# A change to a kernel

A Trainium2 kernel in raw Bass for eight cores. Each change is traced through the code before it is run; then its result is given, and at the end why.

## The inputs

The reference program's inputs, by name, type and shape, before any split over the cores:

~~~text
L0_attn_x: float32 [8, 4096, 1024]
L0_attn_conv_weight: float32 [1024, 1, 4]
L0_attn_conv_bias: float32 [1024]
L0_attn_Wr_w: float32 [1024, 1024]
L0_attn_Wr_b: float32 [1024]
L0_attn_Wi_w: float32 [1024, 1024]
L0_attn_Wi_b: float32 [1024]
L0_attn_log_a: float32 [1024]
L0_attn_out_w: float32 [1024, 1024]
L0_attn_norm_w: float32 [1024]
L0_ffn_W_r: float32 [1024, 1024]
L0_ffn_W_k: float32 [1024, 1024]
L0_ffn_W_v: float32 [1024, 1024]
L0_ffn_mu_r: float32 [1024]
L0_ffn_mu_k: float32 [1024]
~~~

## The kernel

This version passes the check below. Parts that the changes do not touch are left out, as marked.

~~~python
import numpy as np
from contextlib import ExitStack
import concourse.bass as bass
import concourse.mybir as mybir
from concourse.bass_utils import run_bass_kernel_spmd
F32 = mybir.dt.float32
BF16 = mybir.dt.bfloat16
AF = mybir.ActivationFunctionType
ALU = mybir.AluOpType
D = 1024
TOK = 4096
CH = 512
NCH = TOK // CH
KC = D // 128
SUB = CH // 128
LAST = NCH - 1
G = 64
R = 128 // G
NSET = KC // R
HALO = 16
LN_EPS = 1e-5
WARM = 64
RMS_EPS = 1e-6
LOG_CLIP = float(np.log(np.float32(1e-7)))
WNAMES = ("wr", "wi", "ow", "fr", "fk", "fv")
V_LOGA, V_WRB, V_WIB, V_CB, V_MUR, V_MUK, V_TAP = 0, 8, 16, 24, 32, 40, 48
NV = 80
SEMS = (
    "vecs", "nwl",
    "lx0", "lx1", "lx2", "lx3",
    "sto",
    "lQ0", "lQ1", "lQ2", "lQ3",
    "sty0", "sty1", "sty2", "sty3",
    "w_wr0", "w_wr1", "w_wi0", "w_wi1", "w_ow", "w_fr", "w_fk", "w_fva", "w_fvb",
    "g_set", "v_set", "a_set",
    "pt1", "pc", "pr", "pi", "po", "pk", "pf", "pv",
    "ev1", "sgr", "sgi", "xc", "es", "eg", "sqrt", "hb", "oe", "sqo", "sqq",
    "sx", "rl", "sgf", "sv", "n4",
    "bn", "bna", "ln1", "cl", "us", "dl", "uc", "t", "mn", "u", "hs", "hc", "q",
    "x2", "n3", "dd", "xkm", "xk", "xrm", "xr", "fh", "ka", "v", "y",
    "gst", "rs1", "hl1", "kq", "rs3", "rs4",
) + tuple("lX%d%d" % (b, s) for b in range(3) for s in range(4)) + (
    "tr10", "tr11", "tr12", "tr13", "tr30", "tr31", "tr32", "tr33")
def build_nc():
    nc = bass.Bass("TRN2", target_bir_lowering=False)
    x_h = nc.dram_tensor("x", [TOK, D], F32, kind="ExternalInput")
    y_h = nc.dram_tensor("y", [TOK, D], F32, kind="ExternalOutput")
    w_h = {n: nc.dram_tensor(n, [D, D], F32, kind="ExternalInput") for n in WNAMES}
    vecs_h = nc.dram_tensor("vecs", [128, NV], F32, kind="ExternalInput")
    normw_h = nc.dram_tensor("normw", [D], F32, kind="ExternalInput")
    with ExitStack() as st:
        def sb(name, shape, dt):
            return st.enter_context(nc.sbuf_tensor(name, shape, dt))
        S = {n: st.enter_context(nc.semaphore(n)) for n in SEMS}
        w_a = sb("w_a", [128, KC, D], BF16)
        w_b = sb("w_b", [128, KC, D], BF16)
        w_c = sb("w_c", [128, KC, D], BF16)
        wsb = {"wr": w_a, "wi": w_b, "ow": w_c, "fk": w_a, "fr": w_b}
        ident = sb("ident", [128, 128], BF16)
        identg = sb("identg", [128, G], BF16)
# ... lines 61 to 70 left out
        NT = TOK // 128
# ... lines 72 to 91 left out
        gb = sb("gb", [128, KC, CH], F32)
        ob = sb("ob", [128, SUB, D], F32)
        qt = [sb("qt%d" % i, [128, D], F32) for i in range(SUB)]
        ln1 = sb("ln1", [128, SUB, D], BF16)
        ln1F = sb("ln1F", [128, KC, HALO + CH], BF16)
        xc = sb("xc", [128, KC, CH], BF16)
        r16 = sb("r16", [128, KC, CH], BF16)
        tb = sb("tb", [128, KC, CH], BF16)
        dq = sb("dq", [128, KC, CH], BF16)
        hb = sb("hb", [128, KC, CH], BF16)
        ubt = bass.AP(ub, 0, [[KC * (CH + 1), 128], [D, SUB], [1, D]])
        gbt = bass.AP(gb, 0, [[KC * CH, 128], [D, SUB], [1, D]])
        X = [xin[:, :, :], ubt, gbt]
        vout = ob
        n3 = ln1
        dF = bass.AP(ln1, 0, [[SUB * D, 128], [CH, KC], [1, CH]])
        fF = ln1F
        xk, ka = xc, dq
        xr_of = (r16, hb)
        rf = bass.AP(w_c, 0, [[KC * D, 128], [1, KC * D]]).bitcast(F32)
        fva = bass.AP(diag, 0, [[32 * 128, 128], [D, 4], [1, D]])
        fvb = bass.AP(tb, 0, [[KC * CH, 128], [D, 4], [1, D]])
        PS = st.enter_context(nc.psum_tensor("PS", [128, 8 * 512], F32))
        def bank(b):
            return PS[:, b * 512:(b + 1) * 512]
        def tbank(s):
            return PS[:, s * 512:(s + 1) * 512].bitcast(BF16)
        def pair(b):
            return PS[:, b * 512:(b + 2) * 512]
        def rows(h, c, s=None):
            if s is None:
                return h[c * CH:(c + 1) * CH, :].rearrange("(s p) d -> p s d", p=128)
            return h[c * CH + s * 128:c * CH + (s + 1) * 128, :]
        def col(base, m):
            return vecs[:, base + m:base + m + 1]
        class Once:
            def __init__(self, eng):
                self.eng, self.passed = eng, {}
            def wait_ge(self, name, n):
                if n > self.passed.get(name, 0):
                    self.eng.wait_ge(S[name], n)
                    self.passed[name] = n
        def sync_program(sp):
            on = Once(sp)
            def load_x(c, s):
                sp.dma_start(xin[:, s, :], rows(x_h, c, s)).then_inc(S["lx%d" % s], 16)
            def store_o(c):
                on.wait_ge("oe", SUB * (c + 1))
                sp.dma_start(rows(y_h, c), ob[:, :, :]).then_inc(S["sto"], 16)
            def transpose_t1(c):
                for s in range(SUB):
                    on.wait_ge("ln1", SUB * c + s + 1)
                    on.wait_ge("pc", 8 * c)
                    on.wait_ge("hl1", c)
                    sp.dma_start_transpose(ln1F[:, :, HALO + s * 128:HALO + (s + 1) * 128], ln1[:, s, :]
                                           ).then_inc(S["tr1%d" % s], 16)
            def transpose_t3(c):
                for s in range(SUB):
                    on.wait_ge("n3", SUB * c + s + 1)
                    if c >= 1:
                        on.wait_ge("fh", c)
                    else:
                        on.wait_ge("hl1", NCH)
                    sp.dma_start_transpose(fF[:, :, HALO + s * 128:HALO + (s + 1) * 128], n3[:, s, :]
                                           ).then_inc(S["tr3%d" % s], 16)
            def load_q(c):
                for s in range(SUB):
                    if c >= 1:
                        on.wait_ge("x2", SUB * (c - 1) + s + 1)
                    on.wait_ge("sto", 16 * (c + 1))
                    sp.dma_start(qt[s][:, :], rows(y_h, c, s)).then_inc(S["lQ%d" % s], 16)
            def load_X(c, s):
                sp.dma_start(X[c % 3][:, s, :], rows(x_h, c, s)).then_inc(S["lX%d%d" % (c % 3, s)], 16)
            sp.dma_start(vecs[:, :], vecs_h[:, :]).then_inc(S["vecs"], 16)
            for s in range(SUB):
                load_x(0, s)
            for s in range(SUB):
                on.wait_ge("ln1", s + 1)
                load_x(1, s)
            sp.dma_start(nw[:, :], bass.AP(normw_h, 0, [[0, 128], [1, D]])).then_inc(S["nwl"], 16)
            for c in range(NCH):
                if c < LAST:
                    transpose_t1(c + 1)
                else:
                    transpose_t3(0)
                if c == 0:
                    for s in range(SUB):
                        load_x(2, s)
                if c + 3 < NCH:
                    for s in range(SUB):
                        on.wait_ge("ln1", SUB * (c + 2) + s + 1)
                        load_x(c + 3, s)
                if c == 2:
                    load_q(0)
                if c == 5:
                    for s in range(SUB):
                        on.wait_ge("ln1", SUB * LAST + s + 1)
                        load_X(0, s)
                if c == 6:
                    load_q(1)
                if c >= 1:
                    store_o(c - 1)
            on.wait_ge("sqrt", 2 * NCH)
            for s in range(SUB):
                load_X(1, s)
            on.wait_ge("hb", 2 * NCH)
            for s in range(SUB):
                load_X(2, s)
            load_q(2)
            transpose_t3(1)
            store_o(LAST)
            load_q(3)
            for c in range(1, NCH + 1):
                if c < LAST:
                    transpose_t3(c + 1)
                for s in range(SUB):
                    on.wait_ge("y", SUB * (c - 1) + s + 1)
                    sp.dma_start(rows(y_h, c - 1, s), vout[:, s, :]).then_inc(S["sty%d" % s], 16)
                    if c + 2 < NCH:
                        load_X(c + 2, s)
# ... lines 212 to 215 left out
        def gpsimd_program(g):
            on = Once(g)
            step = [0]
            def tt(out, a, b, op):
                if step[0]:
                    on.wait_ge("gst", step[0])
                step[0] += 1
                g.tensor_tensor(out, a, b, op).then_inc(S["gst"], 1)
            def end(out, a, b, op, sem):
                on.wait_ge("gst", step[0])
                g.tensor_tensor(out, a, b, op).then_inc(S[sem], 1)
            def ts(out, a, mul, add):
                if step[0]:
                    on.wait_ge("gst", step[0])
                step[0] += 1
                g.tensor_scalar(out, a, mul, add, ALU.mult, ALU.add).then_inc(S["gst"], 1)
            def ln1_rstd(c, pair):
                on.wait_ge("bna", SUB * c + 2 * pair + 2)
                i = SUB * c + 2 * pair
                ts(tmp[:, 0, i:i + 2], mv[:, i:i + 2, 1], 1.0, LN_EPS)
                end(rs1[:, i:i + 2], tmp[:, 0, i:i + 2], mhalf[:, 0:2], ALU.pow, "rs1")
            def halo(c):
                on.wait_ge("pc", 8 * c)
                g.tensor_copy(ln1F[:, :, HALO - 3:HALO], ln1F[:, :, HALO + CH - 3:HALO + CH]).then_inc(S["hl1"], 1)
            def q_scale(c):
# ... lines 241 to 248 left out
                tt(tmp[:, 6, i:n], tmp[:, 5, i:n], tmp[:, 4, i:n], ALU.subtract)
                tt(tmp[:, 7, i:n], tmp[:, 6, i:n], tmp[:, 1, i:n], ALU.add)
                tt(kk_[:, i:n], tmp[:, 7, i:n], mhalf[:, 0:SUB], ALU.pow)
                end(kmq[:, i:n], kk_[:, i:n], tmp[:, 3, i:n], ALU.mult, "kq")
            def ln3_rstd(c):
                i, n = SUB * c, SUB * (c + 1)
                on.wait_ge("x2", SUB * (c + 1))
                on.wait_ge("sx", SUB * (c + 1))
                ts(tmp[:, 0, i:n], sx1[:, i:n], -1.0 / D, 0.0)
                tt(tmp[:, 1, i:n], tmp[:, 0, i:n], tmp[:, 0, i:n], ALU.mult)
                ts(tmp[:, 2, i:n], sx2[:, i:n], 1.0 / D, LN_EPS)
                tt(tmp[:, 3, i:n], tmp[:, 2, i:n], tmp[:, 1, i:n], ALU.subtract)
                tt(rs3[:, i:n], tmp[:, 3, i:n], mhalf[:, 0:SUB], ALU.pow)
                end(nb3[:, i:n], tmp[:, 0, i:n], rs3[:, i:n], ALU.mult, "rs3")
            def ln4_rstd(c, s):
# ... lines 264 to 266 left out
                on.wait_ge("sv", SUB * c + s + 1)
                tt(tmp[:, 0, i:n], va[:, i:n, 0], va[:, i:n, 1], ALU.add)
                ts(tmp[:, 1, i:n], tmp[:, 0, i:n], -1.0 / D, 0.0)
                tt(tmp[:, 2, i:n], tmp[:, 1, i:n], tmp[:, 1, i:n], ALU.mult)
                ts(tmp[:, 3, i:n], vq[:, i:n], 1.0 / D, LN_EPS)
                tt(tmp[:, 4, i:n], tmp[:, 3, i:n], tmp[:, 2, i:n], ALU.subtract)
                tt(rs4[:, i:n], tmp[:, 4, i:n], mhalf[:, 0:1], ALU.pow)
                tt(tmp[:, 5, i:n], tmp[:, 1, i:n], rs4[:, i:n], ALU.mult)
                end(nb4[:, i:n], tmp[:, 5, i:n], kmq[:, i:n], ALU.subtract, "rs4")
            def weight(name, sem, lo=0, hi=D):
                g.dma_start(wsb[name][:, :, lo:hi],
                            w_h[name][:, lo:hi].rearrange("(k p) d -> p k d", p=128)
                            ).then_inc(S[sem], 16)
            def weight_fv(dst, k, sem):
                g.dma_start(dst, w_h["fv"][k * 128:(k + 4) * 128, :].rearrange("(k p) d -> p k d", p=128)
                            ).then_inc(S[sem], 16)
            g.iota(ob[:, 0, 0:128], [[1, 128]], channel_multiplier=-1,
                   allow_small_or_imprecise_dtypes=True).then_inc(S["g_set"], 1)
            for i, v in enumerate(constvals):
                g.memset(cdb[:, i:i + 1], float(v))
            g.memset(mhalf[:, :], -0.5)
            g.memset(ln1F[:, :, HALO - 3:HALO], 0.0)
            g.memset(ub[:, :, 0:1], 0.0)
            g.memset(hcar[:, :], 0.0).then_inc(S["g_set"], 1)
            on.wait_ge("lx1", 16)
            weight("wr", "w_wr0", 0, 512)
            on.wait_ge("g_set", 2)
            ln1_rstd(0, 0)
            weight("wr", "w_wr1", 512, D)
            ln1_rstd(0, 1)
            weight("wi", "w_wi0", 0, 512)
            weight("wi", "w_wi1", 512, D)
            for c in range(NCH):
                if c == 0:
                    ln1_rstd(1, 0)
                    ln1_rstd(1, 1)
                if c + 1 < NCH:
                    halo(c + 1)
                if c == 0:
                    on.wait_ge("tr13", 16)
                    weight("ow", "w_ow")
                if c + 2 < NCH:
                    ln1_rstd(c + 2, 0)
                    ln1_rstd(c + 2, 1)
                if c == LAST - 1:
                    q_scale(0)
                    ln3_rstd(0)
                if c == LAST:
                    on.wait_ge("pc", 8 * NCH)
                    g.memset(fF[:, :, HALO - 1:HALO], 0.0).then_inc(S["hl1"], 1)
                    on.wait_ge("pr", 8 * NCH)
                    weight("fk", "w_fk")
                    weight_fv(fva, 0, "w_fva")
                    on.wait_ge("pi", 8 * NCH)
                    weight("fr", "w_fr")
                    q_scale(1)
                    on.wait_ge("hs", 8 * NCH)
                    weight_fv(fvb, 4, "w_fvb")
            ln3_rstd(1)
            for c in range(NCH):
                if c >= 1:
                    ln4_rstd(c - 1, 2)
                    ln4_rstd(c - 1, 3)
                if c + 2 < NCH:
                    q_scale(c + 2)
                ln4_rstd(c, 0)
                ln4_rstd(c, 1)
                if c + 2 < NCH:
                    ln3_rstd(c + 2)
            ln4_rstd(LAST, 2)
            ln4_rstd(LAST, 3)
        def tensor_program(pe):
            on = Once(pe)
            def gate(c, name, sem, m):
                for k in range(KC):
                    mm = pe.matmul(bank(m), wsb[name][:, k, m * 128:(m + 1) * 128], xc[:, k, :],
                                   start=(k == 0), stop=(k == KC - 1))
                mm.then_inc(S[sem], 1)
            def conv(p, lo, n, last):
                for tap in range(4):
                    at = HALO - 3 + tap + lo
                    for j in range(R):
                        for i in range(R):
                            m = R * p + j
                            mm = pe.matmul(PS[G * j:G * j + G, (R * p + i) * 512 + lo:(R * p + i) * 512 + lo + n],
                                           diag[G * i:G * i + G, m * 4 + tap, 0:G],
                                           ln1F[G * i:G * i + G, m, at:at + n],
                                           start=(tap == 0), stop=(tap == 3))
                            if last and tap == 3 and j == R - 1:
                                mm.then_inc(S["pc"], 1)
            def transposed(name, c):
                for s in range(SUB):
                    on.wait_ge("%s%d" % (name, s), 16 * c)
            def token_group(act, rhs, sem, j):
                s, half = j // 2, j % 2
                for k in range(KC):
                    mm = pe.matmul(bank(j), act[:, k, s * 128:(s + 1) * 128],
                                   rhs(k)[:, half * 512:(half + 1) * 512],
                                   start=(k == 0), stop=(k == KC - 1))
                mm.then_inc(S[sem], 1)
            def ow(k):
                return w_c[:, k, :]
            def fr(k):
                return w_b[:, k, :]
            def fv(k):
                return fva[:, k, :] if k < 4 else fvb[:, k - 4, :]
            on.wait_ge("v_set", 1)
            for _ in range(WARM):
                pe.matmul(bank(5)[:, 0:128], ident[:, :], ident[:, :], start=True, stop=True)
            def transpose_first(s):
                on.wait_ge("ln1", s + 1)
                if s >= 2:
                    on.wait_ge("ev1", s - 1)
                for j in range(KC):
                    mm = pe.transpose(tbank(6 + s % 2)[:, j * 128:(j + 1) * 128],
                                      ln1[:, s, j * 128:(j + 1) * 128], ident[:, :])
                mm.then_inc(S["pt1"], 1)
            transpose_first(0)
            transpose_first(1)
            on.wait_ge("a_set", 1 + 22)
            on.wait_ge("v_set", 12)
            on.wait_ge("ev1", 2)
            for p in range(NSET - 1):
                conv(p, 0, 256, False)
            transpose_first(2)
            transpose_first(3)
            on.wait_ge("ev1", 4)
            for p in range(NSET - 1):
                conv(p, 256, 256, True)
            conv(NSET - 1, 0, 256, False)
            conv(NSET - 1, 256, 256, True)
            for c in range(NCH):
                on.wait_ge("xc", 8 * (c + 1))
                for m in range(KC):
                    on.wait_ge("w_wr%d" % (m // 4), 16)
                    if c >= 2:
                        on.wait_ge("oe", SUB * (c - 2) + m // 2 + 1)
                    gate(c, "wr", "pr", m)
                for m in range(KC):
                    on.wait_ge("w_wi%d" % (m // 4), 16)
                    on.wait_ge("sgr", 8 * c + m + 1)
                    gate(c, "wi", "pi", m)
                if c < LAST:
                    transposed("tr1", c + 1)
                    for p in range(NSET):
                        on.wait_ge("sgi", 8 * c + R * (p + 1))
                        conv(p, 0, CH, True)
                if c >= 1:
                    on.wait_ge("w_ow", 16)
                    on.wait_ge("hb", 2 * c)
                    for j in range(8):
                        if c < LAST:
                            on.wait_ge("xc", 8 * (c + 1) + j + 1)
                        else:
                            on.wait_ge("sgi", 8 * c + j + 1)
                        token_group(hb, ow, "po", j)
            for c in range(NCH):
                on.wait_ge("w_fk", 16)
                on.wait_ge("xk", c + 1)
                for m in range(KC):
                    if c == 0:
                        on.wait_ge("oe", SUB * (LAST - 1) + m // 2 + 1)
                    else:
                        on.wait_ge("v", 8 * (c - 1) + m + 1)
                    for k in range(KC):
                        mm = pe.matmul(bank(m), wsb["fk"][:, k, m * 128:(m + 1) * 128], xk[:, k, :],
                                       start=(k == 0), stop=(k == KC - 1))
                    mm.then_inc(S["pk"], 1)
                if c == 0:
                    on.wait_ge("hb", 2 * NCH)
                    for j in range(8):
                        on.wait_ge("rl", j // 2 + 1)
                        token_group(hb, ow, "po", j)
                on.wait_ge("w_fr", 16)
                on.wait_ge("xr", c + 1)
                for j in range(8):
                    if c == 0:
                        on.wait_ge("oe", SUB * LAST + j // 2 + 1)
                    else:
                        on.wait_ge("rl", 4 * c + j // 2 + 1)
                    token_group(xr_of[c % 2], fr, "pf", j)
                on.wait_ge("w_fva", 16)
                on.wait_ge("w_fvb", 16)
                on.wait_ge("ka", 2 * (c + 1))
                for j in range(8):
                    on.wait_ge("sgf", 4 * c + j // 2 + 1)
                    token_group(ka, fv, "pv", j)
        def scalar_program(a):
            on = Once(a)
            junk_of = {"n": 0, 0: None, 1: None}
            def square(src, acc, sem, n):
                i = junk_of["n"] % 2
                if junk_of[i]:
                    on.wait_ge(*junk_of[i])
                junk_of[i] = (sem, n)
                junk_of["n"] += 1
                a.activation(junk[i][:, 0:src.free_size()], src, AF.Square, bias=0.0, scale=1.0,
                             accum_out=acc).then_inc(S[sem], 1)
            def sig_r(c, m):
                on.wait_ge("pr", 8 * c + m + 1)
                if c >= 1:
                    on.wait_ge("us", 8 * c)
                    on.wait_ge("es", 8 * c)
                a.activation(r16[:, m, :], bank(m), AF.Sigmoid, bias=col(V_WRB, m), scale=1.0
                             ).then_inc(S["sgr"], 1)
            def sig_i(c, m):
                on.wait_ge("pi", 8 * c + m + 1)
                if c >= 1:
                    on.wait_ge("hs", 8 * c)
                a.activation(tb[:, m, :], bank(m), AF.Sigmoid, bias=col(V_WIB, m), scale=1.0
                             ).then_inc(S["sgi"], 1)
            def evict_xc(c, m):
                on.wait_ge("pc", 8 * c + m + 1)
                if c >= 1:
                    on.wait_ge("pi", 8 * c)
                    on.wait_ge("t", 2 * (c - 1) + m // 4 + 1)
                a.activation(xc[:, m, :], bank(m), AF.Identity, bias=col(V_CB, m), scale=1.0
                             ).then_inc(S["xc"], 1)
            def exp_s(c, m):
                on.wait_ge("uc", 2 * c + m // 4 + 1)
                a.activation(ub[:, m, 1:CH + 1], r16[:, m, :], AF.Exp, bias=0.0,
                             scale=lcol[:, 1, m:m + 1]).then_inc(S["es"], 1)
            def exp_g(c, m):
                on.wait_ge("dl", 2 * c + m // 4 + 1)
                if c >= 1:
                    on.wait_ge("hb", 2 * c)
                    on.wait_ge("hc", c)
                a.activation(gb[:, m, :], dq[:, m, :], AF.Exp, bias=0.0,
                             scale=lcol[:, 0, m:m + 1]).then_inc(S["eg"], 1)
            def sqrt(c, hf):
                on.wait_ge("mn", 2 * c + hf + 1)
                on.wait_ge("eg", 8 * (c + 1))
                fs = slice(4 * hf, 4 * hf + 4)
                a.activation(dq[:, fs, :], ub[:, fs, 1:CH + 1], AF.Sqrt, bias=1.0, scale=-1.0
                             ).then_inc(S["sqrt"], 1)
            def cast_h(c, hf):
                on.wait_ge("hs", 8 * c + 4 * hf + 4)
                if c >= 1:
                    on.wait_ge("po", 8 * c)
                a.activation(hb[:, 4 * hf:4 * hf + 4, :], gb[:, 4 * hf:4 * hf + 4, :], AF.Copy,
                             bias=0.0, scale=1.0).then_inc(S["hb"], 1)
            def evict_o(c, s):
                on.wait_ge("po", 8 * c + 2 * s + 2)
                if c >= 1:
                    on.wait_ge("sto", 16 * c)
                a.activation(ob[:, s, :], pair(2 * s), AF.Copy, bias=0.0, scale=1.0
                             ).then_inc(S["oe"], 1)
            def square_o(c, s):
                i = SUB * c + s
                on.wait_ge("lQ%d" % s, 16 * (c + 1))
                square(qt[s][:, :], so[:, i:i + 1], "sqo", i + 1)
            def square_q(c, s):
                i = SUB * c + s
                on.wait_ge("q", i + 1)
                square(qt[s][:, :], qq[:, i:i + 1], "sqq", i + 1)
            def square_x2(c, s):
                i = SUB * c + s
                on.wait_ge("x2", i + 1)
                square(X[c % 3][:, s, :], sx2[:, i:i + 1], "sx", i + 1)
            def relu(c, h):
                on.wait_ge("pk", 8 * c + 2 * h + 2)
                if c >= 1:
                    on.wait_ge("pv", 8 * c)
                else:
                    on.wait_ge("u", 2 * NCH)
                a.activation(ka[:, 2 * h:2 * h + 2, :], pair(2 * h), AF.Relu, bias=0.0, scale=1.0
                             ).then_inc(S["rl"], 1)
            def sig_f(c, s):
                on.wait_ge("pf", 8 * c + 2 * s + 2)
                if c >= 1:
                    on.wait_ge("v", 8 * (c - 1) + 2 * s + 2)
                else:
                    on.wait_ge("po", 8 * NCH)
                a.activation(rf[:, s * D:(s + 1) * D], pair(2 * s), AF.Sigmoid, bias=0.0, scale=1.0
                             ).then_inc(S["sgf"], 1)
            def square_v(c, s):
                i = SUB * c + s
                on.wait_ge("v", 8 * c + 2 * s + 2)
                square(vout[:, s, :], vq[:, i:i + 1], "sv", i + 1)
            def norm4(c, s):
                i = SUB * c + s
                on.wait_ge("rs4", i + 1)
                a.activation(vout[:, s, :], vout[:, s, :], AF.Identity, bias=nb4[:, i:i + 1],
                             scale=rs4[:, i:i + 1]).then_inc(S["n4"], 1)
            on.wait_ge("g_set", 2)
            on.wait_ge("vecs", 16)
            a.activation(lcol[:, 2, :], vecs[:, V_LOGA:V_LOGA + KC], AF.Sigmoid, bias=0.0, scale=1.0
                         ).then_inc(S["a_set"], 1)
            on.wait_ge("v_set", 128 // G)
            for n in range(22):
                a.activation(diag[:, n, 0:G], identg[:, :], AF.Copy, bias=0.0,
                             scale=vecs[:, V_TAP + n:V_TAP + n + 1]).then_inc(S["a_set"], 1)
            on.wait_ge("a_set", 1)
            a.activation(lcol[:, 3, :], lcol[:, 2, :], AF.Ln, bias=0.0, scale=1.0
                         ).then_inc(S["a_set"], 1)
            for s in range(SUB):
                on.wait_ge("pt1", s + 1)
                a.activation(ln1F[:, 0:KC, HALO + s * 128:HALO + (s + 1) * 128], tbank(6 + s % 2), AF.Copy,
                             bias=0.0, scale=1.0).then_inc(S["ev1"], 1)
            for m in range(KC):
                evict_xc(0, m)
            for c in range(NCH):
                if c >= 1:
                    for hf in range(2):
                        sqrt(c - 1, hf)
                for m in range(KC):
                    sig_r(c, m)
                for m in range(KC):
                    if m == 4 and c >= 1:
                        for hf in range(2):
                            cast_h(c - 1, hf)
                    if m == 6:
                        for s in range(SUB):
                            if c == 3:
                                square_o(0, s)
                            elif c == 5:
                                square_q(0, s)
                    sig_i(c, m)
                    if m == 3 and c == 0:
                        for n in range(4):
                            exp_s(0, n)
                        for n in range(4):
                            exp_g(0, n)
                if c == 0:
                    for m in range(KC):
                        evict_xc(1, m)
                    for m in range(4, KC):
                        exp_s(0, m)
                    for m in range(4, KC):
                        exp_g(0, m)
                elif c < LAST:
# ... lines 598 to 604 left out
                    for s in range(SUB):
                        if c == LAST - 1:
                            evict_o(c - 1, s)
                            square_x2(0, s)
                        else:
                            exp_g(c, 2 * s)
                            exp_g(c, 2 * s + 1)
                            evict_o(c - 1, s)
                    if c == LAST - 1:
                        for m in range(KC):
                            exp_g(c, m)
                else:
                    square_o(1, 0)
                    square_o(1, 1)
# ... lines 619 to 634 left out
            for c in range(NCH):
                if c == 0:
# ... lines 637 to 663 left out
                    square_q(2, 3)
                else:
                    if c + 2 < NCH:
                        square_o(c + 2, 0)
# ... lines 668 to 700 left out
        def vector_program(v):
            on = Once(v)
            def ln1_stats(c, s):
                i = SUB * c + s
                on.wait_ge("lx%d" % s, 16 * (c + 1))
                for half in range(2):
                    v.bn_stats(bnst[:, i, 6 * half:6 * half + 6],
                               xin[:, s, half * 512:(half + 1) * 512]).then_inc(S["bn"], 1)
                on.wait_ge("bn", 2 * i + 2)
                v.bn_aggr(mv[:, i, :], bnst[:, i, :]).then_inc(S["bna"], 1)
            def ln1_norm(c, s):
                i = SUB * c + s
                on.wait_ge("rs1", 2 * c + s // 2 + 1)
                on.wait_ge("bna", i + 1)
                if c == 1:
                    on.wait_ge("pt1", s + 1)
                elif c >= 2:
                    on.wait_ge("tr1%d" % s, 16 * (c - 1))
                v.tensor_scalar(ln1[:, s, :], xin[:, s, :], mv[:, i, 0:1], rs1[:, i:i + 1],
                                ALU.subtract, ALU.mult).then_inc(S["ln1"], 1)
            def scan_r(c, m):
                on.wait_ge("sgr", 8 * c + m + 1)
                v.tensor_single_scalar(r16[:, m, :], r16[:, m, :], lcol[:, 2, m:m + 1], ALU.min
                                       ).then_inc(S["cl"], 1)
                on.wait_ge("cl", 8 * c + m + 1)
                if c >= 1:
                    on.wait_ge("uc", 2 * c)
                    on.wait_ge("sqrt", 2 * c)
                v.tensor_tensor_scan(ub[:, m, 1:CH + 1], r16[:, m, :],
                                     bass.AP(lcol, 3 * KC + m, [[4 * KC, 128], [0, CH]]),
                                     ub[:, m, 0:1], ALU.add, ALU.min).then_inc(S["us"], 1)
            def steps(c, hf):
                on.wait_ge("us", 8 * c + 4 * hf + 4)
                if c >= 1:
                    on.wait_ge("u", 2 * c)
                v.tensor_tensor(dq[:, 4 * hf:4 * hf + 4, :], ub[:, 4 * hf:4 * hf + 4, 1:CH + 1],
                                ub[:, 4 * hf:4 * hf + 4, 0:CH], ALU.subtract).then_inc(S["dl"], 1)
            def carry_r(c, hf):
                on.wait_ge("dl", 2 * c + hf + 1)
                v.tensor_copy(ub[:, 4 * hf:4 * hf + 4, 0], ub[:, 4 * hf:4 * hf + 4, CH]
                              ).then_inc(S["uc"], 1)
            def mul_t(c, hf):
                on.wait_ge("sgi", 8 * c + 4 * hf + 4)
                v.tensor_tensor(tb[:, 4 * hf:4 * hf + 4, :], tb[:, 4 * hf:4 * hf + 4, :],
                                xc[:, 4 * hf:4 * hf + 4, :], ALU.mult).then_inc(S["t"], 1)
            def min_s(c, hf):
                on.wait_ge("es", 8 * c + 4 * hf + 4)
                v.tensor_single_scalar(ub[:, 4 * hf:4 * hf + 4, 1:CH + 1],
                                       ub[:, 4 * hf:4 * hf + 4, 1:CH + 1], 1.0 - 1e-6, ALU.min
                                       ).then_inc(S["mn"], 1)
            def mul_u(c, hf):
                on.wait_ge("sqrt", 2 * c + hf + 1)
                on.wait_ge("t", 2 * c + hf + 1)
                fs = slice(4 * hf, 4 * hf + 4)
                v.tensor_tensor(tb[:, fs, :], tb[:, fs, :],
                                dq[:, fs, :], ALU.mult).then_inc(S["u"], 1)
            def scan_h(c, m):
                on.wait_ge("u", 2 * c + m // 4 + 1)
                on.wait_ge("eg", 8 * c + m + 1)
                if c >= 1:
                    on.wait_ge("hc", c)
                v.tensor_tensor_scan(gb[:, m, :], gb[:, m, :], tb[:, m, :], hcar[:, m:m + 1],
                                     ALU.mult, ALU.add).then_inc(S["hs"], 1)
            def carry_h(c):
                on.wait_ge("hs", 8 * (c + 1))
                v.tensor_copy(hcar[:, :], gb[:, :, CH - 1]).then_inc(S["hc"], 1)
            def mul_q(c, s):
                i = SUB * c + s
                on.wait_ge("sqo", i + 1)
                on.wait_ge("nwl", 16)
                v.scalar_tensor_tensor(qt[s][:, :], qt[s][:, :], 1.0, nw[:, :], ALU.mult, ALU.mult,
                                       accum_out=qa[:, i:i + 1]).then_inc(S["q"], 1)
            def add_x2(c, s):
                i = SUB * c + s
                xt = X[c % 3][:, s, :]
                on.wait_ge("lX%d%d" % (c % 3, s), 16 * (c // 3 + 1))
                on.wait_ge("sqq", i + 1)
                on.wait_ge("kq", c + 1)
                v.scalar_tensor_tensor(xt, qt[s][:, :], kk_[:, i:i + 1], xt, ALU.mult, ALU.add,
                                       accum_out=sx1[:, i:i + 1]).then_inc(S["x2"], 1)
            def norm3(c, s):
                i = SUB * c + s
                on.wait_ge("rs3", c + 1)
                on.wait_ge("sx", i + 1)
                if c >= 1:
                    on.wait_ge("tr3%d" % s, 16 * c)
                    on.wait_ge("xkm", 8 * c)
                    on.wait_ge("xrm", 8 * c)
                else:
                    on.wait_ge("tr1%d" % s, 16 * (NCH - 1))
                v.tensor_scalar(n3[:, s, :], X[c % 3][:, s, :], rs3[:, i:i + 1], nb3[:, i:i + 1],
                                ALU.mult, ALU.add).then_inc(S["n3"], 1)
            def shift_diff(c):
                for s in range(SUB):
                    on.wait_ge("tr3%d" % s, 16 * (c + 1))
                if c >= 1:
                    on.wait_ge("fh", c)
                v.tensor_tensor(dF, fF[:, :, HALO:HALO + CH], fF[:, :, HALO - 1:HALO + CH - 1], ALU.subtract
                                ).then_inc(S["dd"], 1)
                on.wait_ge("dd", c + 1)
            def mix(c, out, vec, mul_sem, sem):
                for m in range(KC):
                    v.tensor_single_scalar(out[:, m, :], dF[:, m, :], col(vec, m), ALU.mult
                                           ).then_inc(S[mul_sem], 1)
                on.wait_ge(mul_sem, 8 * (c + 1))
                v.tensor_tensor(out[:, :, :], out[:, :, :], fF[:, :, HALO - 1:HALO + CH - 1], ALU.add
                                ).then_inc(S[sem], 1)
            def mix_k(c):
                if c >= 1:
                    on.wait_ge("pk", 8 * c)
                else:
                    on.wait_ge("t", 2 * NCH)
                    on.wait_ge("pi", 8 * NCH)
                mix(c, xk, V_MUK, "xkm", "xk")
            def mix_r(c):
                if c >= 2:
                    on.wait_ge("pf", 8 * (c - 1))
                elif c == 1:
                    on.wait_ge("po", 8 * NCH)
                else:
                    on.wait_ge("us", 8 * NCH)
                    on.wait_ge("es", 8 * NCH)
                mix(c, xr_of[c % 2], V_MUR, "xrm", "xr")
            def halo_f(c):
                on.wait_ge("xk", c + 1)
                on.wait_ge("xr", c + 1)
                v.tensor_copy(fF[:, :, HALO - 1], fF[:, :, HALO + CH - 1]).then_inc(S["fh"], 1)
            def square_k(c, hf):
                on.wait_ge("rl", 4 * c + 2 * hf + 2)
                v.tensor_tensor(ka[:, 4 * hf:4 * hf + 4, :], ka[:, 4 * hf:4 * hf + 4, :],
                                ka[:, 4 * hf:4 * hf + 4, :], ALU.mult).then_inc(S["ka"], 1)
            def evict_v(c, j):
# ... lines 833 to 837 left out
                if c >= 1:
                    on.wait_ge("sty%d" % s, 16 * c)
                else:
                    on.wait_ge("sto", 16 * NCH)
                v.scalar_tensor_tensor(vout[:, s, cols], bank(j), 1.0,
                                       rf[:, s * D + half * 512:s * D + (half + 1) * 512],
                                       ALU.mult, ALU.mult, accum_out=va[:, i, half:half + 1]
                                       ).then_inc(S["v"], 1)
            def add_y(c, s):
                on.wait_ge("n4", SUB * c + s + 1)
                v.tensor_tensor(vout[:, s, :], vout[:, s, :], X[c % 3][:, s, :], ALU.add
                                ).then_inc(S["y"], 1)
            on.wait_ge("g_set", 1)
            v.tensor_single_scalar(ident[:, :], ob[:, 0, 0:128], 0.0, ALU.is_equal
                                   ).then_inc(S["v_set"], 1)
            on.wait_ge("v_set", 1)
            v.tensor_tensor(identg[:, :], ident[:, 0:64], ident[:, 64:128], ALU.add
                            ).then_inc(S["v_set"], 1)
            on.wait_ge("v_set", 2)
            on.wait_ge("vecs", 16)
            for n in range(22, 32):
                v.tensor_single_scalar(diag[:, n, 0:G], identg[:, :], vecs[:, V_TAP + n:V_TAP + n + 1],
                                       ALU.mult).then_inc(S["v_set"], 1)
            for s in range(SUB):
                ln1_stats(0, s)
                if s % 2 == 1:
                    ln1_norm(0, s - 1)
                    ln1_norm(0, s)
            on.wait_ge("a_set", 24)
            v.tensor_single_scalar(lcol[:, 0, :], lcol[:, 3, :], 8.0, ALU.mult).then_inc(S["v_set"], 1)
            v.tensor_single_scalar(lcol[:, 1, :], lcol[:, 3, :], 16.0, ALU.mult).then_inc(S["v_set"], 1)
            v.tensor_scalar(lcol[:, 2, :], lcol[:, 3, :], -8.0, 1e-30, ALU.mult, ALU.max
                            ).then_inc(S["v_set"], 1)
            on.wait_ge("v_set", 15)
            v.reciprocal(lcol[:, 3, :], lcol[:, 2, :]).then_inc(S["v_set"], 1)
            on.wait_ge("v_set", 16)
            v.tensor_single_scalar(lcol[:, 2, :], lcol[:, 3, :], -LOG_CLIP, ALU.mult
                                   ).then_inc(S["v_set"], 1)
            on.wait_ge("v_set", 17)
            v.tensor_single_scalar(lcol[:, 3, :], lcol[:, 3, :], 80.0, ALU.mult
                                   ).then_inc(S["v_set"], 1)
            on.wait_ge("v_set", 18)
            for s in range(SUB):
                ln1_stats(1, s)
                if s % 2 == 1:
                    ln1_norm(1, s - 1)
                    ln1_norm(1, s)
            for c in range(NCH):
                if c >= 1:
                    if c == LAST:
                        for s in range(SUB):
                            norm3(0, s)
                    for hf in range(2):
                        mul_u(c - 1, hf)
                    for m in range(KC):
                        scan_h(c - 1, m)
                    carry_h(c - 1)
                    if c == LAST:
                        shift_diff(0)
                for m in range(KC):
                    scan_r(c, m)
                    if m == 3:
                        steps(c, 0)
                        carry_r(c, 0)
                        mul_t(c, 0)
                    if m == 6:
                        mul_t(c, 1)
                if c == LAST:
                    mix_k(0)
                steps(c, 1)
                carry_r(c, 1)
                if c + 2 < NCH:
                    for s in range(SUB):
                        ln1_stats(c + 2, s)
                elif c == LAST - 1:
                    for s in range(SUB):
                        add_x2(0, s)
                if c == 4:
                    for s in range(SUB):
                        mul_q(0, s)
                min_s(c, 0)
# ... lines 919 to 928 left out
            for c in range(NCH):
                if c == 0:
# ... lines 931 to 938 left out
                    for s in range(SUB):
                        mul_q(2, s)
                else:
                    add_y(c - 1, 0)
                    add_y(c - 1, 1)
# ... lines 944 to 983 left out
_NC_CACHE = {}
def kernel(L0_attn_x, L0_attn_conv_weight, L0_attn_conv_bias, L0_attn_Wr_w,
# ... lines 986 to 991 left out
    def f32(a):
        return np.asarray(a, dtype=np.float32)
    def per_feature(a):
        return f32(a).reshape(KC, 128, -1).transpose(1, 0, 2).reshape(128, -1)
    perm = np.arange(D).reshape(NSET, R, R, G).transpose(0, 2, 1, 3).reshape(D)
    x = f32(L0_attn_x)
    shared = {
        "wr": np.ascontiguousarray(f32(L0_attn_Wr_w).T[perm][:, perm]),
        "wi": np.ascontiguousarray(f32(L0_attn_Wi_w).T[perm][:, perm]),
        "ow": np.ascontiguousarray(f32(L0_attn_out_w).T[perm]),
        "fr": np.ascontiguousarray(f32(L0_ffn_W_r).T),
# ... lines 1003 to 1020 left out
~~~

## The check

Each version is built for the chip and then run in the instruction-level simulator with its race detector on. The run must end, and the outputs must be finite and agree with the reference within bounds. A version can fail by a data race, a semaphore race, a deadlock, NaN or inf, wrong values, a read of memory that it has not written, or a refusal by the build. The simulator fills memory that was never written with NaN and refuses most reads of bytes that still belong to an earlier tile.

## Change 1, to the kernel above

~~~diff
--- before.py
+++ after.py
@@ -31,7 +31,9 @@
     "sto",
     "lQ0", "lQ1", "lQ2", "lQ3",
     "sty0", "sty1", "sty2", "sty3",
-    "w_wr0", "w_wr1", "w_wi0", "w_wi1", "w_ow", "w_fr", "w_fk", "w_fva", "w_fvb",
+    "w_ow", "w_fr", "w_fk", "w_fva", "w_fvb",
+    "lw0", "lw1", "lw2", "lw3", "lw4", "lw5", "lw6", "lw7",
+    "cwa", "cwv",
     "g_set", "v_set", "a_set",
     "pt1", "pc", "pr", "pi", "po", "pk", "pf", "pv",
     "ev1", "sgr", "sgi", "xc", "es", "eg", "sqrt", "hb", "oe", "sqo", "sqq",
@@ -112,6 +114,8 @@
         fva = bass.AP(diag, 0, [[32 * 128, 128], [D, 4], [1, D]])
         fvb = bass.AP(tb, 0, [[KC * CH, 128], [D, 4], [1, D]])
         PS = st.enter_context(nc.psum_tensor("PS", [128, 8 * 512], F32))
+        stage = {"wr": [gbt[:, k, :] for k in range(4)] + [t[:, :] for t in qt],
+                 "wi": [ob[:, k, :] for k in range(4)] + [gbt[:, k, :] for k in range(4)]}
         def bank(b):
             return PS[:, b * 512:(b + 1) * 512]
         def tbank(s):
@@ -163,8 +167,21 @@
             def load_X(c, s):
                 sp.dma_start(X[c % 3][:, s, :], rows(x_h, c, s)).then_inc(S["lX%d%d" % (c % 3, s)], 16)
             sp.dma_start(vecs[:, :], vecs_h[:, :]).then_inc(S["vecs"], 16)
+            def load_w(name, k):
+                sp.dma_start(stage[name][k], w_h[name][k * 128:(k + 1) * 128, :]).then_inc(S["lw%d" % k], 16)
             for s in range(SUB):
                 load_x(0, s)
+            for k in range(KC):
+                load_w("wr", k)
+            on.wait_ge("v_set", 1)
+            for k in range(4):
+                load_w("wi", k)
+            for k in range(4, KC):
+                if k < 7:
+                    on.wait_ge("cwa", k - 3)
+                else:
+                    on.wait_ge("cwv", 1)
+                load_w("wi", k)
             for s in range(SUB):
                 on.wait_ge("ln1", s + 1)
                 load_x(1, s)
@@ -182,6 +199,7 @@
                         on.wait_ge("ln1", SUB * (c + 2) + s + 1)
                         load_x(c + 3, s)
                 if c == 2:
+                    on.wait_ge("cwv", 9)
                     load_q(0)
                 if c == 5:
                     for s in range(SUB):
@@ -288,14 +306,9 @@
             g.memset(ln1F[:, :, HALO - 3:HALO], 0.0)
             g.memset(ub[:, :, 0:1], 0.0)
             g.memset(hcar[:, :], 0.0).then_inc(S["g_set"], 1)
-            on.wait_ge("lx1", 16)
-            weight("wr", "w_wr0", 0, 512)
             on.wait_ge("g_set", 2)
             ln1_rstd(0, 0)
-            weight("wr", "w_wr1", 512, D)
             ln1_rstd(0, 1)
-            weight("wi", "w_wi0", 0, 512)
-            weight("wi", "w_wi1", 512, D)
             for c in range(NCH):
                 if c == 0:
                     ln1_rstd(1, 0)
@@ -339,6 +352,13 @@
             on = Once(pe)
             def gate(c, name, sem, m):
                 for k in range(KC):
+                    if c == 0 and m == 0:
+                        if name == "wr":
+                            on.wait_ge("cwa", min(k + 1, 3))
+                            on.wait_ge("cwv", max(k - 2, 0))
+                        else:
+                            on.wait_ge("cwa", 3 + (k + 1) // 2)
+                            on.wait_ge("cwv", 5 + k // 2 + 1)
                     mm = pe.matmul(bank(m), wsb[name][:, k, m * 128:(m + 1) * 128], xc[:, k, :],
                                    start=(k == 0), stop=(k == KC - 1))
                 mm.then_inc(S[sem], 1)
@@ -398,12 +418,10 @@
             for c in range(NCH):
                 on.wait_ge("xc", 8 * (c + 1))
                 for m in range(KC):
-                    on.wait_ge("w_wr%d" % (m // 4), 16)
                     if c >= 2:
                         on.wait_ge("oe", SUB * (c - 2) + m // 2 + 1)
                     gate(c, "wr", "pr", m)
                 for m in range(KC):
-                    on.wait_ge("w_wi%d" % (m // 4), 16)
                     on.wait_ge("sgr", 8 * c + m + 1)
                     gate(c, "wi", "pi", m)
                 if c < LAST:
@@ -488,6 +506,8 @@
                              scale=lcol[:, 1, m:m + 1]).then_inc(S["es"], 1)
             def exp_g(c, m):
                 on.wait_ge("dl", 2 * c + m // 4 + 1)
+                if c == 0:
+                    on.wait_ge("cwv", 9)
                 if c >= 1:
                     on.wait_ge("hb", 2 * c)
                     on.wait_ge("hc", c)
@@ -548,6 +568,10 @@
                 on.wait_ge("rs4", i + 1)
                 a.activation(vout[:, s, :], vout[:, s, :], AF.Identity, bias=nb4[:, i:i + 1],
                              scale=rs4[:, i:i + 1]).then_inc(S["n4"], 1)
+            def cast_w(name, k):
+                on.wait_ge("lw%d" % k, 16 if name == "wr" else 32)
+                a.activation(wsb[name][:, k, :], stage[name][k], AF.Copy, bias=0.0, scale=1.0
+                             ).then_inc(S["cwa"], 1)
             on.wait_ge("g_set", 2)
             on.wait_ge("vecs", 16)
             a.activation(lcol[:, 2, :], vecs[:, V_LOGA:V_LOGA + KC], AF.Sigmoid, bias=0.0, scale=1.0
@@ -559,11 +583,18 @@
             on.wait_ge("a_set", 1)
             a.activation(lcol[:, 3, :], lcol[:, 2, :], AF.Ln, bias=0.0, scale=1.0
                          ).then_inc(S["a_set"], 1)
-            for s in range(SUB):
+            def evict_first(s):
                 on.wait_ge("pt1", s + 1)
                 a.activation(ln1F[:, 0:KC, HALO + s * 128:HALO + (s + 1) * 128], tbank(6 + s % 2), AF.Copy,
                              bias=0.0, scale=1.0).then_inc(S["ev1"], 1)
-            for m in range(KC):
+            cast_w("wr", 0)
+            evict_first(0)
+            evict_first(1)
+            cast_w("wr", 1)
+            cast_w("wr", 2)
+            evict_first(2)
+            evict_first(3)
+            for m in range(4):
                 evict_xc(0, m)
             for c in range(NCH):
                 if c >= 1:
@@ -571,6 +602,8 @@
                         sqrt(c - 1, hf)
                 for m in range(KC):
                     sig_r(c, m)
+                    if c == 0 and m < 4:
+                        cast_w("wi", 2 * m + 1)
                 for m in range(KC):
                     if m == 4 and c >= 1:
                         for hf in range(2):
@@ -863,6 +896,14 @@
                 if s % 2 == 1:
                     ln1_norm(0, s - 1)
                     ln1_norm(0, s)
+            def cast_w(name, k):
+                on.wait_ge("lw%d" % k, 16 if name == "wr" else 32)
+                v.tensor_copy(wsb[name][:, k, :], stage[name][k]).then_inc(S["cwv"], 1)
+            for k in range(3, KC):
+                cast_w("wr", k)
+            for m in range(4, KC):
+                on.wait_ge("pc", m + 1)
+                v.tensor_single_scalar(xc[:, m, :], bank(m), col(V_CB, m), ALU.add).then_inc(S["xc"], 1)
             on.wait_ge("a_set", 24)
             v.tensor_single_scalar(lcol[:, 0, :], lcol[:, 3, :], 8.0, ALU.mult).then_inc(S["v_set"], 1)
             v.tensor_single_scalar(lcol[:, 1, :], lcol[:, 3, :], 16.0, ALU.mult).then_inc(S["v_set"], 1)
@@ -877,6 +918,9 @@
             v.tensor_single_scalar(lcol[:, 3, :], lcol[:, 3, :], 80.0, ALU.mult
                                    ).then_inc(S["v_set"], 1)
             on.wait_ge("v_set", 18)
+            for m in range(4):
+                cast_w("wi", 2 * m)
+                scan_r(0, m)
             for s in range(SUB):
                 ln1_stats(1, s)
                 if s % 2 == 1:
@@ -895,7 +939,8 @@
                     if c == LAST:
                         shift_diff(0)
                 for m in range(KC):
-                    scan_r(c, m)
+                    if c >= 1 or m >= 4:
+                        scan_r(c, m)
                     if m == 3:
                         steps(c, 0)
                         carry_r(c, 0)
~~~

### Trace

1. The hunks, in the diff's order.
 - SEMS: drops `w_wr0/1` and `w_wi0/1`, adds `lw0`..`lw7`, `cwa`, `cwv`.
 - `stage`: eight fp32 [128, 1024] staging rows per weight. wr uses gb 0..3 and qt 0..3; wi uses ob 0..3 and gb 0..3.
 - SP: `load_w` is added. Eight wr loads, then eight wi loads, all on `lw%d`.
 - SP: a `cwv` 9 wait before `load_q(0)`.
 - Pool: the casting weight DMAs and the `lx1` wait go.
 - PE `gate`: waits on `cwa`/`cwv` at c=0, m=0; the old weight waits go.
 - ACT: `exp_g` waits for `cwv` 9 at c=0; `cast_w` is added and interleaved; `evict_xc(0, m)` only for m<4.
 - DVE: five wr casts, xc for m=4..7, four wi casts interleaved with `scan_r(0, 0..3)`; the main loop skips those scans.

2. Names. Do removed semaphores still have readers? The two PE lines `on.wait_ge("w_wr%d"...)` and `w_wi%d` are removed along with the Pool increments. The names in SEMS number 101 before and 107 after, below the 256 per core. This closes.

3. Operand legality. The SP loads move fp32 DRAM rows to fp32 SBUF, so there is no cast; the Trainium skill ties casting during DMA to GpSimd, and here ACT and DVE do the cast. The new DVE line reads one PSUM operand, `bank(m)`, plus a pointer scalar, and writes bf16 SBUF, which is permitted. Nothing illegal appears.

4. Cast counters. ACT order: wr0, wr1, wr2 give `cwa` 1..3; wi1, wi3, wi5, wi7 give 4..7. DVE order: wr3..wr7 give `cwv` 1..5; wi0, wi2, wi4, wi6 give 6..9.
 PE for wr: k=0 asks cwa 1; k=2 asks cwa 3; k=3 asks cwv 1; k=7 asks cwv 5. For wi: k=0 asks cwa 3 and cwv 6; k=1 asks cwa 4; k=2 asks cwv 7; k=7 asks cwa 7 and cwv 9. Every block is covered, and each counter has one incrementing engine.

5. Staging reuse. wi 4, 5, 6 overwrite gb 0, 1, 2 after cwa 1, 2, 3, which are the casts of wr 0, 1, 2. wi 7 overwrites gb 3 after cwv 1, the cast of wr 3. wi 0 overwrites ob 0, whose iota values are read by the ident instruction; `on.wait_ge("v_set", 1)` is that instruction's completion. The qt rows wait for cwv 9 before `load_q(0)`. `exp_g(0, ...)` writes gb after cwv 9, and ACT's own reads of wi 5 and wi 7 are covered through `pi`, which follows PE's wait for `cwa` 7. `evict_o(0, s)` writes ob after `po`, which follows the wi gates. Buffer reuse is covered, provided the casts themselves wait rightly.

6. Does a cast wait rightly for its load? The writer is
 `sp.dma_start(stage[name][k], ...).then_inc(S["lw%d" % k], 16)`
 and the reader waits `on.wait_ge("lw%d" % k, 16 if name == "wr" else 32)`.
 For k=0, SP issues wr0 into gb 0 on `lw0`. It goes on through wr7, waits only for `v_set` 1, and issues wi0 into ob 0, again on `lw0`. `v_set` 1 comes from DVE's ident after Pool's iota; neither waits for any `lw`. So wr0 and wi0 can both be in flight on `lw0`, and ACT's `lw0 >= 16` is not ordered before the second DMA's increments.
 The Trainium skill says a DMA runs on up to 16 engines that finish independently, that completion is not FIFO per issuing engine, and that two DMAs in flight sharing one semaphore can let a wait pass before the first has landed. The wait for 16 can therefore be met by a mixture of wr0 and wi0 increments.

7. Could another wait separate the pairs? For k=1, 2, 3 the situation is that of k=0: the `wi` loop `for k in range(4)` has no wait inside. For k=4, SP waits `cwa` 1, which proves wr0 was cast, but wr4 lands in qt 0 on `lw4`, and its cast is DVE's second one. Nothing orders `lw4 >= 16` on DVE before wi4's increments. k=5 waits cwa 2 and k=6 waits cwa 3, neither of which concerns `lw5` or `lw6`. k=7 waits cwv 1 (wr3), while wr7 is the fifth DVE cast. So all eight semaphores carry two loads with no consumer wait between them. The waits guard bytes, not the count.

8. Comparison with the other DMA semaphores. `load_x(1, s)` waits `ln1` s+1, which follows the passing of `lx%d` 16. `transpose_t1(c + 1)` waits `ln1` of that chunk, and `ln1_norm` waits the earlier `tr1%d`. There the previous count has been consumed before the next increment; `lw` lacks this link.

9. The `xc` semaphore now has ACT and DVE increments for c=0. Can `xc >= 8` be met otherwise? `evict_xc(1, m)` needs `pi` 8, which follows PE's `xc` 8 wait. So the first eight are exactly ACT's m=0..3 and DVE's m=4..7, and this closes.

10. Banks. DVE reads bank 4..7 after `pc` m+1 while ACT reads banks 0..3, so the banks differ. PE's first gate waits for `xc` 8 before rewriting any of them. No conflict is found.

11. Deadlock. SP blocks at cwa 1..3. ACT reaches wr2 after `evict_first(1)`, which needs `pt1` 2 and hence `ln1` 2; those need only x chunk 0 and Pool's `rs1`. DVE's xc 4..7 needs `pc`, which needs `ev1` 4 and so `ln1` 4, all earlier on DVE. `cast_w("wi", 0)` then `scan_r(0, 0)` waits `sgr` 1, for which PE needs only wr casts. ACT then runs wi1 after `sig_r(0, 0)`, and so on through m=3. The wi loads are all issued by then. `load_x(1, s)` follows the wi loads, and DVE reads it after `scan_r(0, 3)`. No cycle appears in the printed lines.

12. DVE scans. `scan_r(0, 0..3)` runs after `v_set` 18, so lcol is final; the main loop resumes at m=4 with `cl` and `us` at 4, and `steps(0, 0)` still asks `us` 4. This closes.

13. Left-out lines of sync_program, tensor_program, gpsimd_program and the others do not bear on the early `lw` traffic, whose whole issue sequence is printed.

14. Weighing: the one fault is the sharing of `lw0`..`lw7` by two unordered loads each. It arises in the program's first phase, before any output, and stands on the ordering edges whatever the timing. A data race on gb or qt would be its consequence. The forecast is a semaphore race.

Verdict before the run: it fails with a semaphore race (chance of passing: 9 in 100).

### Result

The version failed with a semaphore race.

~~~text
SemaphoreRace: Activation (I-5922) waits for semaphore $120 lw0 >= 16, which can be met by SP (I-8140) (incremented it to 16) and also by SP (I-8149) (incremented it to 32): on hardware the wait may pass after either.
~~~

## Trying a fix

Steps 6 and 7 found this. In the message, I-8140 is SP's load of `wr` block 0 and I-8149 its load of `wi` block 0; I-5922 is ACT's `cast_w("wr", 0)`. A repair must give the two loads separate counts, for all eight blocks and both casting engines.

~~~diff
--- before.py
+++ after.py
@@ -33,5 +33,6 @@
     "sty0", "sty1", "sty2", "sty3",
     "w_ow", "w_fr", "w_fk", "w_fva", "w_fvb",
-    "lw0", "lw1", "lw2", "lw3", "lw4", "lw5", "lw6", "lw7",
+    "lwr0", "lwr1", "lwr2", "lwr3", "lwr4", "lwr5", "lwr6", "lwr7",
+    "lwi0", "lwi1", "lwi2", "lwi3", "lwi4", "lwi5", "lwi6", "lwi7",
     "cwa", "cwv",
     "g_set", "v_set", "a_set",
@@ -169,5 +170,5 @@
             sp.dma_start(vecs[:, :], vecs_h[:, :]).then_inc(S["vecs"], 16)
             def load_w(name, k):
-                sp.dma_start(stage[name][k], w_h[name][k * 128:(k + 1) * 128, :]).then_inc(S["lw%d" % k], 16)
+                sp.dma_start(stage[name][k], w_h[name][k * 128:(k + 1) * 128, :]).then_inc(S["l%s%d" % (name, k)], 16)
             for s in range(SUB):
                 load_x(0, s)
@@ -570,5 +571,5 @@
                              scale=rs4[:, i:i + 1]).then_inc(S["n4"], 1)
             def cast_w(name, k):
-                on.wait_ge("lw%d" % k, 16 if name == "wr" else 32)
+                on.wait_ge("l%s%d" % (name, k), 16)
                 a.activation(wsb[name][:, k, :], stage[name][k], AF.Copy, bias=0.0, scale=1.0
                              ).then_inc(S["cwa"], 1)
@@ -898,5 +899,5 @@
                     ln1_norm(0, s)
             def cast_w(name, k):
-                on.wait_ge("lw%d" % k, 16 if name == "wr" else 32)
+                on.wait_ge("l%s%d" % (name, k), 16)
                 v.tensor_copy(wsb[name][:, k, :], stage[name][k]).then_inc(S["cwv"], 1)
             for k in range(3, KC):
~~~

Each of the sixteen semaphores now receives one load and one wait for its full 16, so no other increment can meet that wait. The list grows from 107 to 115 names, below 256. The byte guards `cwa`, `cwv` and `v_set` stay. ACT's reads of gb before `exp_g(0, ...)` are covered through `pi`, which follows PE's wait for `cwa` 7. A second fault hidden behind the first remains possible but none appears in the printed lines. Chance of passing: 88 in 100.

The patched version passed the check.

The pass confirms that one semaphore per load removes the reported race and that no other fault shows in the simulator; the patched version was not run on a chip. The patch cures the fault: it adds no wait and gives up no overlap, only eight more semaphores. Both `cast_w` definitions and all eight blocks are mended, though no run tested one hunk alone. The statement before the run that a repair must give the two loads separate counts is too strict: by the rule below, a wait on SP before each `wi` load that orders it after the `wr` load of the same block has landed would also do, but would give up overlap. The printed lines show no other place to mend.

## Why change 1 failed

The rule comes from the message and the Trainium skill's DMA page: while a consumer waits for a DMA count, no increment that the wait does not count may be able to help meet it. A further increment is safe when it is ordered after the wait, or after the increments that the wait counts; here the `wi` load is ordered after neither. Before the change each of the four wr and wi loads had its own semaphore, `w_wr0`, `w_wr1`, `w_wi0` and `w_wi1`.

A chip could be harmed: by that page, the later transfer's early engine completions can fill the count, and `cast_w` could then read rows of wr0 that have not landed. That was not tried on a chip.

The trace in hindsight. Step 6 decided it, and step 7 rightly extended it to all eight semaphores, though the message names only `lw0`.

Step 11 is false twice. "those need only x chunk 0 and Pool's `rs1`" omits `g_set`, `vecs` and `v_set`, which DVE and PE also wait for. "PE needs only wr casts" omits `on.wait_ge("xc", 8 * (c + 1))`, so `xc` 8 is needed too. Neither creates a cycle, since those counts come earlier.

The counts 101 and 107, the `cwa` and `cwv` thresholds and the `us` 4 check recount correctly. Step 1 is too broad in saying that Pool's casting weight DMAs go: only the four for wr and wi do, and `weight("ow", "w_ow")` and the later ones stay. Step 13 wrongly names tensor_program among the functions with left-out lines: it is printed whole. The patched version's pass supports steps 5, 9, 10 and the conclusion of step 11 in the simulator.

To carry over. When a change issues a second DMA on a semaphore, find the wait that orders that issue after the consumer's pass of the first count, or after the first DMA's full completion. If neither exists and a wait does not count the second DMA's increments, give the second DMA its own semaphore or add such a wait. Waits that protect the buffer bytes, such as `cwa` and `cwv` here, need not do so.
